# A change to a kernel

A Trainium2 kernel in raw Bass. Each change is traced through the code before it is run; then its result is given, and at the end why.

## The inputs

From the reference program:

~~~python
kernel_name = 'mk_decoder_preln_d1_seqx_r8_5bb291'
~~~

The reference program's inputs, by name, type and shape:

~~~text
x: float32 [8, 256, 128]
ctx_1024: float32 [8, 256, 128]
L0_attn_norm_w: float32 [128]
L0_attn_Wq: float32 [128, 1024]
L0_attn_Wkv: float32 [128, 2048]
L0_attn_Wout: float32 [1024, 128]
L0_attn_Wg: float32 [128, 16]
L0_ffn_Wg: float32 [128, 12]
L0_ffn_Wup: float32 [12, 128, 512]
L0_ffn_bup: float32 [12, 512]
L0_ffn_Wdown: float32 [12, 512, 128]
L0_ffn_bdown: float32 [12, 128]
~~~

## The kernel

This version passes the check below. Parts that the changes do not touch are left out, as marked.

~~~python
from contextlib import ExitStack
import numpy as np
import concourse.bass as bass
from concourse import mybir
F32 = mybir.dt.float32
BF16 = mybir.dt.bfloat16
I32 = mybir.dt.int32
ALU = mybir.AluOpType
ACT = mybir.ActivationFunctionType
AX = mybir.AxisListType
P = 128
B, S, D = 8, 256, 128
T = S // P
NT = B * T
H, DH = 16, 64
PAIRS = H // 2
VW = DH + 1
BLOCKS = 3
RH, RD = 16, 8
HALF = RH * RD * RD // 2
E, HID, TOPK = 12, 512, 3
HC = HID // P
CHUNK = 512
SCALE = DH ** -0.5
NEG = -3.0e38
FOUND = 3.0e38
LN_EPS = 1e-5
RMS_EPS = float(np.finfo(np.float32).eps)
MAGIC = float(0x5F3759DF)
MAX8 = 8
LGW = E + MAX8
def retention_tables():
    half = RD // 2
# ... lines 34 to 40 left out
    sign = np.tile([-1.0, 1.0], half)
# ... lines 42 to 47 left out
def bc(ap, dim, n):
    shape = list(ap.shape)
    return ap.unsqueeze(dim).broadcast_to(shape[:dim] + [n] + shape[dim:])
def decoder(nc, x, ctx, norm_w, wq, wkv, wout, wg, f_wg, f_wup, f_bup, f_wdown, f_bdown, tables, out):
    with ExitStack() as stack:
        def sb(name, shape, dt=F32):
            return stack.enter_context(nc.sbuf_tensor(name, shape, dt))
        def bank(name):
            return stack.enter_context(nc.psum_tensor(name, [P, 512], F32))
        def sem(name):
            return stack.enter_context(nc.semaphore(name))
# ... lines 59 to 96 left out
        pT = sb("pT", [P, 2, 2, BLOCKS * P])
# ... lines 98 to 100 left out
        oT = sb("oT", [P, PAIRS, T, P])
        x1b = sb("x1b", [P, T, D])
        x2b = sb("x2b", [P, T, D])
# ... lines 104 to 109 left out
        ctx_b = sb("ctx_b", [P, T, D])
        kq1 = sb("kq1", [P, T, D])
        kq2 = sb("kq2", [P, T, D])
        kt = sb("kt", [P, T, D])
        qt = sb("qt", [P, T, D])
        kv = sb("kv", [P, T, 2, HALF])
        prod = sb("prod", [P, HALF])
        ret = sb("ret", [P, T, D])
        lg = sb("lg", [P, T, LGW])
        top = sb("top", [P, T, MAX8])
        pick = sb("pick", [P, T, MAX8])
        rep = sb("rep", [P, T, LGW])
        hit = sb("hit", [P, T, E])
# ... lines 123 to 135 left out
        zb = bank("zb")
        tb = [bank("tb_a"), bank("tb_b")]
        ob = bank("ob")
        xb = bank("xb")
        pair_bank = [s1, [zb, ob]]
        ld_x, ld_w, ld_wo, ld_c, ld_ctx, stored = (
            sem(n) for n in ("ld_x", "ld_w", "ld_wo", "ld_c", "ld_ctx", "stored"))
        ld_e = [sem("ld_e_even"), sem("ld_e_odd")]
        consts = sem("consts")
        consts_v = sem("consts_v")
        pw_T, pw_A, aw_T, aw_A = sem("pw_T"), sem("pw_A"), sem("aw_T"), sem("aw_A")
        stat1 = sem("stat1")
        pe_S, pe_T, pe_PV, pe_OT, pe_Z, pe_XT, pe_G, pe_V, pe_OUT, pe_RET, pe_XN, pe_LG = (
            sem(n) for n in ("pe_S", "pe_T", "pe_PV", "pe_OT", "pe_Z", "pe_XT", "pe_G", "pe_V", "pe_OUT",
                             "pe_RET", "pe_XN", "pe_LG"))
        v_nm, v_PT, v_norm, v_oT, v_V, v_x1, v_xn2, v_ret, v_x2, v_xn3, v_lg, v_dl, v_cw, v_xrn, v_chain = (
            sem(n) for n in ("v_nm", "v_PT", "v_norm", "v_oT", "v_V", "v_x1", "v_xn2", "v_ret", "v_x2", "v_xn3",
                             "v_lg", "v_dl", "v_cw", "v_xrn", "v_chain"))
        a_P, a_z, a_PT, a_V, a_xT, a_ge, a_xn3T, a_el = (
            sem(n) for n in ("a_P", "a_z", "a_PT", "a_V", "a_xT", "a_ge", "a_xn3T", "a_el"))
        p_kv, p_q, p_keep, p_chain = (sem(n) for n in ("p_kv", "p_q", "p_keep", "p_chain"))
        f_bias, f_cT, f_cs, f_b, f_acc, f_up, f_gelu, f_dn, f_sum = (
            sem(n) for n in ("f_bias", "f_cT", "f_cs", "f_b", "f_acc", "f_up", "f_gelu", "f_dn", "f_sum"))
        def at(b, per, k):
            if isinstance(b, tuple):
                return b[0] * per + (b[1] * per + k)
            return b * per + k
        def wait(eng, s, value):
            if not isinstance(value, int) or value > 0:
                eng.wait_ge(s, value)
        def back(b):
            return (b[0], b[1] - 1) if isinstance(b, tuple) else b - 1
        def tile_of(b, t):
            return (b[0] * T + (b[1] * T + t)) if isinstance(b, tuple) else b * T + t
        def lagged(cur, prev, s, lag):
            b = cur if s >= lag else prev
            if b is None:
                return None
            return b, (s - lag) % PAIRS
        block = stack.enter_context(nc.Block())
        @block.sync
        def _(sp):
            sp.dma_start(x_all[:, :, :], x.rearrange("b (t p) d -> p (b t) d", p=P)).then_inc(ld_x, 16)
            sp.dma_start(wq_sb[:, :], wq).then_inc(ld_w, 16)
            sp.dma_start(wkv_sb[:, :], wkv).then_inc(ld_w, 16)
            sp.dma_start(normw_sb[:, :], norm_w.rearrange("(p a) -> p a", a=1)).then_inc(ld_c, 16)
            sp.dma_start(tab[:, :, :, :], tables).then_inc(ld_c, 16)
            sp.dma_start(wg_sb[:, :], wg).then_inc(ld_c, 16)
            sp.dma_start(ctx_b[:, :, :], ctx[0].rearrange("(t p) d -> p t d", p=P)).then_inc(ld_ctx, 16)
            sp.dma_start(wout_sb[:, :, :], wout.rearrange("(c p) d -> p c d", p=P)).then_inc(ld_wo, 16)
            sp.dma_start(fwg_sb[:, :], f_wg).then_inc(ld_wo, 16)
            sp.dma_start(bdown_sb[:, :], f_bdown).then_inc(ld_wo, 16)
            sp.dma_start(bup_rows[:, :], f_bup.rearrange("e (c p) -> (e c) p", p=P)).then_inc(ld_wo, 16)
            for e in range(2):
                sp.dma_start(wup_sb[:, e, :], f_wup[e]).then_inc(ld_e[e], 16)
                sp.dma_start(wdn_sb[:, e, :, :], f_wdown[e].rearrange("(c p) d -> p c d", p=P)).then_inc(ld_e[e], 16)
            ctx_v = ctx.rearrange("b (t p) d -> b p t d", p=P)
            with sp.Fori(0, B - 1) as i:
                sp.wait_ge(p_kv, i + 1)
                sp.dma_start(ctx_b[:, :, :], ctx_v[bass.ds(i + 1, 1)].rearrange("a p t d -> p (a t) d")).then_inc(ld_ctx, 16)
            up_v = f_wup
            dn_v = f_wdown.rearrange("e (c p) d -> e p c d", p=P)
            with sp.Fori(0, E // 2 - 1) as i:
                for e in range(2):
                    sp.wait_ge(f_dn, i * (2 * NT) + (e + 1) * NT)
                    sp.dma_start(wup_sb[:, e, :], up_v[bass.ds(i * 2 + (e + 2), 1)].rearrange("a p n -> p (a n)")).then_inc(ld_e[e], 16)
                    sp.dma_start(wdn_sb[:, e, :, :], dn_v[bass.ds(i * 2 + (e + 2), 1)].rearrange("a p c d -> p (a c) d")).then_inc(ld_e[e], 16)
            sp.wait_ge(f_sum, E * NT)
            sp.dma_start(out.rearrange("b (t p) d -> p (b t) d", p=P), x_all[:, :, :]).then_inc(stored, 16)
            sp.wait_ge(stored, 16)
        @block.gpsimd
        def _(pool):
            pool.memset(ident[:, :], 0.0).then_inc(p_chain, 1)
            pool.memset(ident16[:, :], 0.0).then_inc(p_chain, 1)
            pool.memset(mask16[:, :, :], 0.0).then_inc(p_chain, 1)
            pool.memset(tri[:, :], 1.0).then_inc(p_chain, 1)
            pool.wait_ge(p_chain, 4)
            for m in (ident, ident16):
                pool.affine_select(out=m[:, :], in_=m[:, :], compare_op=ALU.not_equal, fill=1.0, base=0,
                                   pattern=[[-1, P]], channel_multiplier=1).then_inc(consts, 1)
            pool.affine_select(out=mask16[:, :, :], in_=mask16[:, :, :], compare_op=ALU.is_ge, fill=NEG, base=0,
                               pattern=[[0, 2], [-1, P]], channel_multiplier=1).then_inc(consts, 1)
            pool.affine_select(out=tri[:, :], in_=tri[:, :], compare_op=ALU.is_ge, fill=0.0, base=0,
                               pattern=[[1, P]], channel_multiplier=-1).then_inc(consts, 1)
            pool.wait_ge(ld_c, 48)
            LINKS = 3 + 1 + 3
            BASE = 4
            def rotate(b, link0, src, dst, which):
                c, s = tab[:, 2 * which], tab[:, 2 * which + 1]
                def pairs(a):
                    return a.rearrange("p t (n two) -> p t n two", two=2)
                pool.tensor_tensor(kq1[:, :, :], src[:, :, :], c, ALU.mult).then_inc(p_chain, 1)
                for a, o in ((0, 1), (1, 0)):
                    pool.tensor_tensor(pairs(kq2[:, :, :])[:, :, :, a], pairs(src[:, :, :])[:, :, :, o],
                                       pairs(s)[:, :, :, a], ALU.mult).then_inc(p_chain, 1)
                pool.wait_ge(p_chain, at(b, LINKS, BASE + link0 + 3))
                return pool.tensor_tensor(dst[:, :, :], kq1[:, :, :], kq2[:, :, :], ALU.add)
            def outer(b):
                pool.wait_ge(ld_ctx, at(b, 16, 16))
                wait(pool, pe_RET, at(b, 4, 0))
                rotate(b, 0, ctx_b, kt, 1).then_inc(p_chain, 1)
                pool.wait_ge(p_chain, at(b, LINKS, BASE + 4))
                for t in range(T):
                    k = kt[:, t, :].rearrange("p (h d) -> p h d", h=RH)
                    v = ctx_b[:, t, :].rearrange("p (h e) -> p h e", h=RH)
                    o = kv[:, t, :, :].rearrange("p a (h d e) -> p (a h) d e", d=RD, e=RD)
                    ins = pool.tensor_tensor(o, bc(k, 3, RD), bc(v, 2, RD), ALU.mult)
                ins.then_inc(p_kv, 1)
            def queries(b):
                pool.wait_ge(v_xn2, at(b, 1, 1))
                rotate(b, 4, xn2, qt, 0).then_inc(p_q, 1)
            def keep(b):
                pool.wait_ge(v_x2, at(b, 1, 1))
                pool.tensor_copy(x_all[:, bass.ds(tile_of(b, 0), T), :], x2b[:, :, :])
                pool.wait_ge(a_xn3T, at(b, 1, 1))
                pool.tensor_copy(xn3T_all[:, bass.ds(tile_of(b, 0) * P, S)], xn3T[:, :])
                pool.wait_ge(v_cw, at(b, 1, 1))
                pool.tensor_copy(cw_all[:, bass.ds(tile_of(b, 0), T), :], cwb[:, :, :]).then_inc(p_keep, 1)
            outer(0)
            with pool.Fori(0, B - 1) as i:
                queries((i, 0))
                outer((i, 1))
                keep((i, 0))
            queries(B - 1)
            keep(B - 1)
        @block.scalar
        def _(act):
            for s in range(PAIRS):
                act.wait_ge(pw_T, s + 1)
                act.activation(wT[:, s % 2, :, :].rearrange("p a d -> p (a d)"), tb[s % 2][:, 0:2 * P], ACT.Copy).then_inc(aw_T, 1)
                act.wait_ge(pw_A, s + 1)
                for h in range(2):
                    ins = act.activation(a_sb[:, 2 * s + h, :], pair_bank[s % 2][h][:, 0:P], ACT.Copy)
                ins.then_inc(aw_A, 1)
            act.wait_ge(pw_A, PAIRS + 1)
            act.activation(bup_sb[:, :, :].rearrange("p e c -> p (e c)"), s0[:, 0:E * HC], ACT.Copy).then_inc(aw_A, 1)
            act.wait_ge(ld_c, 48)
            def xT_out(b):
                act.wait_ge(pe_XT, at(b, 1, 1))
                act.activation(xT[:, :], zb[:, 0:S], ACT.Copy, scale=normw_sb[:, 0:1]).then_inc(a_xT, 1)
            def z_out(b, s):
                act.wait_ge(pe_Z, at(b, PAIRS, s + 1))
                act.activation(z_sb[:, :, :].rearrange("p h j -> p (h j)"), zb[:, :], ACT.Copy).then_inc(a_z, 1)
            def probs(b, s):
                act.wait_ge(v_nm, at(b, PAIRS, s + 1))
                w = s % 2
                for h in range(2):
                    act.activation(p_sb[:, w, h, 0:P], s0[:, h * P:(h + 1) * P], ACT.Exp,
                                   bias=nmx[:, w, 0, h:h + 1], scale=SCALE)
                    ins = act.activation(p_sb[:, w, h, P:3 * P], s1[w][:, h * S:(h + 1) * S], ACT.Exp,
                                         bias=nmx[:, w, 1, h:h + 1], scale=SCALE)
                ins.then_inc(a_P, 1)
            def pT_out(b, s):
                act.wait_ge(pe_T, at(b, PAIRS, s + 1))
                act.activation(pT[:, s % 2, 1, :], tb[1][:, 0:BLOCKS * P], ACT.Copy).then_inc(a_PT, 1)
            def v_out(b, n, src, t, half):
                act.wait_ge(pe_V, at(b, 4, n))
                act.activation(v_sb[:, t, half * 8:half * 8 + 8, 0:DH], src[:, :].rearrange("p (h d) -> p h d", h=8), ACT.Copy).then_inc(a_V, 1)
            def step(cur, prev, nxt, s):
                if cur is not None and nxt is not None and s == PAIRS - 1:
                    xT_out(nxt)
                if (w := lagged(cur, prev, s, 1)) and (cur is not None or s < 1):
                    pT_out(*w)
                if cur is not None:
                    probs(cur, s)
                    if s + 1 < PAIRS:
                        z_out(cur, s + 1)
                    elif nxt is not None:
                        z_out(nxt, 0)
                    if s == 0:
                        act.wait_ge(pe_G, at(cur, 1, 1))
                        act.activation(gexp[:, :, :].rearrange("p t h -> p (t h)"), xb[:, 32:32 + T * H], ACT.Exp, scale=-1.0).then_inc(a_ge, 1)
                    if s == 1:
                        v_out(cur, 1, xb, 0, 0)
                        v_out(cur, 4, tb[1], 1, 0)
                if prev is not None:
                    if s == 6:
                        act.wait_ge(pe_XN, at(prev, 1, 1))
                        wait(act, p_keep, at(prev, 1, 0))
                        act.activation(xn3T[:, :], xb[:, 0:S], ACT.Copy).then_inc(a_xn3T, 1)
                    if s == 7:
                        act.wait_ge(v_dl, at(prev, 1, 1))
                        act.activation(el[:, :, :], dl[:, :, :], ACT.Exp).then_inc(a_el, 1)
            xT_out(0)
            z_out(0, 0)
# ... lines 321 to 330 left out
            with act.Fori(0, E // 2) as i:
                for e in range(2):
                    act.activation(bup_now[:, e, :], bup_sb[:, bass.ds(i * 2 + e, 1), :].rearrange("p a c -> p (a c)"), ACT.Copy).then_inc(f_bias, 1)
                    act.wait_ge(f_bias, i * 2 + (e + 1))
                    for c in range(NT * P // CHUNK):
# ... lines 336 to 341 left out
        def _(pe):
# ... lines 343 to 362 left out
            pe.transpose(s0[:, 0:E * HC], bup_rows[:, :], ident[0:E * HC, 0:E * HC]).then_inc(pw_A, 1)
            pe.wait_ge(aw_A, PAIRS + 1)
            def x_T(b):
                pe.wait_ge(v_xrn, at(b, 1, 1))
                if b != 0:
                    pe.wait_ge(a_z, at(back(b), PAIRS, PAIRS))
                    pe.wait_ge(v_oT, at(back(b), PAIRS, PAIRS - 4))
                for t in range(T):
                    ins = pe.transpose(zb[:, t * P:(t + 1) * P], xrn[:, t, :], ident[:, :])
                ins.then_inc(pe_XT, 1)
            def z_of(b, s, turned):
                wait(pe, v_oT, turned)
                if s == 0:
                    pe.wait_ge(a_xT, at(b, 1, 1))
                wait(pe, a_z, at(b, PAIRS, s))
                if s == 3:
                    pe.wait_ge(v_V, at(b, 2, 1))
                for h in range(2):
                    ins = pe.matmul(zb[:, h * S:(h + 1) * S], a_sb[:, 2 * s + h, :], xT[:, :], start=True, stop=True)
                ins.then_inc(pe_Z, 1)
            def scores(b, s):
                pe.wait_ge(a_z, at(b, PAIRS, s + 1))
                wait(pe, a_P, at(b, PAIRS, s - 1))
                w = s % 2
                zz = z_sb[:, :, :]
                s1v = s1[w][:, :].rearrange("p (h j) -> p h j", h=2)
                s0v = s0[:, 0:S].rearrange("p (h j) -> p h j", h=2)
                pe.matmul(s1v, xT[:, P:2 * P], zz, start=True, stop=False, skip_group_check=True)
                pe.matmul(s1v[:, :, P:2 * P], ident16[:, :], mask16[:, :, :], start=False, stop=True, skip_group_check=True)
                wait(pe, a_P, at(b, PAIRS, s))
                pe.matmul(s0v, xT[:, 0:P], zz[:, :, 0:P], start=True, stop=False, skip_group_check=True)
                pe.matmul(s0v, ident16[:, :], mask16[:, :, :], start=False, stop=True, skip_group_check=True).then_inc(pe_S, 1)
            def turn(b, s):
                pe.wait_ge(a_P, at(b, PAIRS, s + 1))
                wait(pe, v_PT, at(b, PAIRS, s))
                wait(pe, a_PT, at(b, PAIRS, s))
                if s == 1:
                    pe.wait_ge(v_V, at(b, 2, 2))
                    pe.wait_ge(a_V, at(b, 2, 2))
                for h in range(2):
                    for k in range(BLOCKS):
                        ins = pe.transpose(tb[h][:, k * P:(k + 1) * P], p_sb[:, s % 2, h, k * P:(k + 1) * P], ident[:, :])
                ins.then_inc(pe_T, 1)
            def weigh(b, s):
                pe.wait_ge(v_PT, at(b, PAIRS, s + 1))
                pe.wait_ge(a_PT, at(b, PAIRS, s + 1))
                wait(pe, v_norm, at(b, PAIRS, s))
                if s == 0:
                    pe.wait_ge(v_V, at(b, 2, 2))
                    pe.wait_ge(a_V, at(b, 2, 2))
                for h in range(2):
                    for qt_, blocks in ((0, (0,)), (1, (1, 2))):
                        for n, k in enumerate(blocks):
                            c = (qt_ * 2 + h) * VW
                            ins = pe.matmul(ob[:, c:c + VW], pT[:, s % 2, h, k * P:(k + 1) * P],
                                            v_sb[:, n, 2 * s + h, :], start=(n == 0), stop=(n == len(blocks) - 1))
                ins.then_inc(pe_PV, 1)
            def o_turn(b, s, z_out_of):
                pe.wait_ge(v_norm, at(b, PAIRS, s + 1))
                wait(pe, a_z, z_out_of)
                wait(pe, v_oT, at(b, PAIRS, s))
                for t in range(T):
                    ins = pe.transpose(zb[:, t * P:(t + 1) * P], o_sb[:, s % 2, t, :], ident[:, :])
                ins.then_inc(pe_OT, 1)
            def gates(b, prev):
                if prev is not None:
                    pe.wait_ge(v_nm, at(b, PAIRS, 1))
                for t in range(T):
                    ins = pe.matmul(xb[:, 32 + t * H:32 + (t + 1) * H], xT[:, t * P:(t + 1) * P], wg_sb[:, :], start=True, stop=True)
                ins.then_inc(pe_G, 1)
            def values(b, prev):
                pe.wait_ge(a_ge, at(b, 1, 1))
                plan = ((xb, 0, 0), (zb, 1, 1), (tb[0], 0, 1), (tb[1], 1, 0))
                for n, (dst, t, half) in enumerate(plan):
                    if n == 1:
                        pe.wait_ge(a_z, at(b, PAIRS, 3))
                        if prev is not None:
                            pe.wait_ge(v_oT, at(prev, PAIRS, 7))
                    if n == 2:
                        pe.wait_ge(v_PT, at(b, PAIRS, 1))
                        pe.wait_ge(a_PT, at(b, PAIRS, 1))
                    o = H * DH + half * 512
                    pe.matmul(dst[:, :], xT[:, t * P:(t + 1) * P], wkv_sb[:, o:o + 512], start=True, stop=True).then_inc(pe_V, 1)
            def project(b):
                pe.wait_ge(v_oT, at(b, PAIRS, PAIRS))
                for t in range(T):
                    for s in range(PAIRS):
                        ins = pe.matmul(xb[:, t * P:(t + 1) * P], oT[:, s, t, :], wout_sb[:, s, :], start=(s == 0), stop=(s == PAIRS - 1))
                ins.then_inc(pe_OUT, 1)
            def state(b, t, half):
                n = 2 * t + half
                if n == 0:
                    pe.wait_ge(v_x1, at(b, 1, 1))
                    pe.wait_ge(p_kv, at(b, 1, 1))
                else:
                    pe.wait_ge(v_ret, at(b, 4, n))
                if t:
                    pe.matmul(xb[:, :], ones[:, :], kv[:, 0, half, :], start=True, stop=False)
                pe.matmul(xb[:, :], tri[:, :], kv[:, t, half, :], start=(t == 0), stop=True).then_inc(pe_RET, 1)
            def ffn_in(b):
                pe.wait_ge(v_xn3, at(b, 1, 1))
                pe.wait_ge(v_ret, at(b, 4, 4))
                for t in range(T):
                    ins = pe.transpose(xb[:, t * P:(t + 1) * P], xn3[:, t, :], ident[:, :])
                ins.then_inc(pe_XN, 1)
            def logits(b):
                pe.wait_ge(a_xn3T, at(b, 1, 1))
                for t in range(T):
                    ins = pe.matmul(xb[:, t * E:(t + 1) * E], xn3T[:, t * P:(t + 1) * P], fwg_sb[:, :], start=True, stop=True)
                ins.then_inc(pe_LG, 1)
# ... lines 473 to 519 left out
            for s in range(PAIRS):
                step(None, B - 1, None, s)
            pe.wait_ge(p_keep, B)
            for n in range(NT):
                if n >= 2:
# ... lines 525 to 527 left out
                if n >= 2:
                    pe.wait_ge(f_acc, n - 1)
                pe.matmul(tb[n % 2][:, 0:P], cwT[:, n % 2, :], bdown_sb[:, :], start=True, stop=True).then_inc(f_b, 1)
            pe.wait_ge(f_acc, NT)
            nch = NT * P // CHUNK
            ups = s1 + tb
            downs = [zb, ob]
            with pe.Fori(0, E // 2) as i:
                for e in range(2):
                    pe.wait_ge(ld_e[e], i * 32 + 32)
                    for c in range(nch):
                        g = e * nch + c
                        def up(c, g):
                            for n in range(HC):
                                if isinstance(g, int):
                                    pe.wait_ge(f_gelu, i * (2 * nch * HC) + ((g - 1) * HC + n + 1)) if g > 0 else None
                                pe.matmul(ups[n][:, :], wup_sb[:, e, n * P:(n + 1) * P],
                                          xn3T_all[:, c * CHUNK:(c + 1) * CHUNK], start=True, stop=True).then_inc(f_up, 1)
# ... lines 546 to 559 left out
        def _(dve):
            dve.memset(ones[:, :], 1.0).then_inc(consts_v, 1)
            dve.memset(v_sb[:, :, :, DH:VW], 1.0).then_inc(consts_v, 1)
            dve.memset(lg[:, :, E:LGW], NEG).then_inc(consts_v, 1)
            dve.memset(pick[:, :, TOPK:MAX8], NEG).then_inc(consts_v, 1)
            def rsqrt(link, out_, val, n):
                y, a, t = nwy[:, 0:n], nwa[:, 0:n], nwt[:, 0:n]
                link(dve.tensor_single_scalar(t.bitcast(I32), val.bitcast(I32), 1, ALU.logical_shift_right))
                link(dve.tensor_scalar(y.bitcast(I32), t.bitcast(I32), -1.0, MAGIC, ALU.mult, ALU.add))
                for k in range(4):
                    link(dve.scalar_tensor_tensor(a, y, -0.5, y, ALU.mult, ALU.mult))
                    link(dve.scalar_tensor_tensor(t, a, 1.0, val, ALU.mult, ALU.mult))
                    link(dve.scalar_tensor_tensor(y if k < 3 else out_, t, 1.5, y, ALU.add, ALU.mult))
            n1 = [0]
            def link1(ins):
                n1[0] += 1
                ins.then_inc(stat1, 1)
                dve.wait_ge(stat1, n1[0])
            dve.wait_ge(ld_x, 16)
# ... lines 579 to 583 left out
            link1(ins)
            link1(dve.tensor_scalar(r_ln[:, :], mv[:, :, 1], LN_EPS, None, ALU.add))
            rsqrt(link1, r_ln[:, :], r_ln[:, :], NT)
            link1(dve.tensor_tensor(ms[:, :], r_ln[:, :], r_ln[:, :], ALU.mult))
            link1(dve.tensor_tensor(rs1[:, :], ms[:, :], mv[:, :, 1], ALU.mult))
            link1(dve.tensor_scalar(ms[:, :], rs1[:, :], RMS_EPS, None, ALU.add))
            rsqrt(link1, ms[:, :], ms[:, :], NT)
            link1(dve.tensor_tensor(rs1[:, :], ms[:, :], r_ln[:, :], ALU.mult))
            FIRST, CHAIN = 22, 71
            seen = [0]
            def chain(b):
                def link(ins, carry=False):
                    seen[0] += 1
                    ins.then_inc(v_chain, 1)
                    count = seen[0] if b == 0 else at(back(b), CHAIN, FIRST + seen[0])
                    dve.wait_ge(v_chain, count)
                    if carry:
                        dve.memset(spare[:, :], 0.0)
                return link
            def norm_in(b):
                wait(dve, pe_XT, at(b, 1, 0))
                for t in range(T):
                    n = tile_of(b, t)
                    ins = dve.tensor_scalar(xrn[:, t, :], x_all[:, bass.ds(n, 1), :].rearrange("p a d -> p (a d)"),
                                            mv[:, bass.ds(n, 1), 0], rs1[:, bass.ds(n, 1)], ALU.subtract, ALU.mult)
                ins.then_inc(v_xrn, 1)
            def maxima(b, s, link):
                dve.wait_ge(pe_S, at(b, PAIRS, s + 1))
                w = s % 2
                dve.tensor_reduce(mx[:, w, 0, :], s0[:, 0:S].rearrange("p (h j) -> p h j", h=2), AX.X, ALU.max)
                link(dve.tensor_reduce(mx[:, w, 1, :], s1[w][:, :].rearrange("p (h j) -> p h j", h=2), AX.X, ALU.max))
                dve.tensor_scalar(nmx[:, w, :, :], mx[:, w, :, :], -SCALE, None, ALU.mult).then_inc(v_nm, 1)
            def pT_out(b, s):
                dve.wait_ge(pe_T, at(b, PAIRS, s + 1))
                dve.tensor_copy(pT[:, s % 2, 0, :], tb[0][:, 0:BLOCKS * P]).then_inc(v_PT, 1)
            def normalise(b, s, link):
                if s == 0:
                    dve.wait_ge(a_ge, at(b, 1, 1))
                    link(dve.tensor_scalar(gate1[:, :, :], gexp[:, :, :], 1.0, None, ALU.add))
                    link(dve.reciprocal(gate[:, :, :], gate1[:, :, :]))
                dve.wait_ge(pe_PV, at(b, PAIRS, s + 1))
                o = ob[:, 0:4 * VW].rearrange("p (t h v) -> p t h v", t=T, h=2)
                link(dve.reciprocal(rr[:, :, :], o[:, :, :, DH]))
                link(dve.tensor_tensor(rg[:, :, :], rr[:, :, :], gate[:, :, 2 * s:2 * s + 2], ALU.mult))
                dve.tensor_tensor(o_sb[:, s % 2, :, :].rearrange("p t (h v) -> p t h v", h=2), o[:, :, :, 0:DH],
                                  bc(rg[:, :, :], 3, DH), ALU.mult).then_inc(v_norm, 1)
            def oT_out(b, s):
                dve.wait_ge(pe_OT, at(b, PAIRS, s + 1))
                dve.tensor_copy(oT[:, s, :, :].rearrange("p t i -> p (t i)"), zb[:, 0:S]).then_inc(v_oT, 1)
            def v_out(b, n, src, t, half):
                dve.wait_ge(pe_V, at(b, 4, n))
                dve.tensor_copy(v_sb[:, t, half * 8:half * 8 + 8, 0:DH], src[:, :].rearrange("p (h d) -> p h d", h=8)).then_inc(v_V, 1)
            def layernorm(link, src, dst):
                for t in range(T):
                    ins = dve.bn_stats(bst[:, t, :], src[:, t, :])
                link(ins, carry=True)
                for t in range(T):
                    ins = dve.bn_aggr(bmv[:, t, :], bst[:, t, :])
                link(ins)
                link(dve.tensor_scalar(brs[:, :], bmv[:, :, 1], LN_EPS, None, ALU.add))
                rsqrt(link, brs[:, :], brs[:, :], T)
                for t in range(T):
                    ins = dve.tensor_scalar(dst[:, t, :], src[:, t, :], bmv[:, t, 0:1], brs[:, t:t + 1], ALU.subtract, ALU.mult)
                return ins
            def first_residual(b, link):
                dve.wait_ge(pe_OUT, at(b, 1, 1))
                ins = dve.tensor_tensor(x1b[:, :, :], x_all[:, bass.ds(tile_of(b, 0), T), :],
                                        xb[:, 0:S].rearrange("p (t d) -> p t d", t=T), ALU.add)
                ins.then_inc(v_x1, 1)
                dve.wait_ge(v_x1, at(b, 1, 1))
                layernorm(link, x1b, xn2).then_inc(v_xn2, 1)
            def read_state(b, t, half, link):
                dve.wait_ge(pe_RET, at(b, 4, 2 * t + half + 1))
                if t == 0 and half == 0:
                    dve.wait_ge(p_q, at(b, 1, 1))
                q = qt[:, t, half * 64:(half + 1) * 64].rearrange("p (h d) -> p h d", h=8)
                dve.tensor_tensor(prod[:, :].rearrange("p (h e d) -> p h e d", h=8, e=RD),
                                  xb[:, :].rearrange("p (h d e) -> p h e d", h=8, d=RD),
                                  bc(q, 2, RD), ALU.mult).then_inc(v_ret, 1)
                dve.wait_ge(v_ret, at(b, 4, 2 * t + half + 1))
                link(dve.tensor_reduce(ret[:, t, half * 64:(half + 1) * 64], prod[:, :].rearrange("p (n d) -> p n d", d=RD), AX.X, ALU.add))
            def second_residual(b, link):
                wait(dve, p_keep, at(b, 1, 0))
                dve.tensor_tensor(x2b[:, :, :], x1b[:, :, :], ret[:, :, :], ALU.add).then_inc(v_x2, 1)
                dve.wait_ge(v_x2, at(b, 1, 1))
                layernorm(link, x2b, xn3).then_inc(v_xn3, 1)
            def route_a(b, link):
                dve.wait_ge(pe_LG, at(b, 1, 1))
                dve.tensor_copy(lg[:, :, 0:E], xb[:, 0:T * E].rearrange("p (t e) -> p t e", t=T)).then_inc(v_lg, 1)
                dve.wait_ge(consts_v, 4)
                dve.wait_ge(v_lg, at(b, 1, 1))
                for t in range(T):
                    ins = dve.max(top[:, t, :], lg[:, t, :])
                link(ins)
                dve.tensor_tensor(dl[:, :, :], lg[:, :, 0:E], bc(top[:, :, 0], 2, E), ALU.subtract).then_inc(v_dl, 1)
                link(dve.tensor_copy(pick[:, :, 0:TOPK], top[:, :, 0:TOPK]), carry=True)
                for t in range(T):
                    ins = dve.match_replace(rep[:, t, :], pick[:, t, :], lg[:, t, :], FOUND)
                link(ins)
                link(dve.tensor_single_scalar(hit[:, :, :], rep[:, :, 0:E], FOUND, ALU.is_equal))
            def route_b(b, link):
                dve.wait_ge(a_el, at(b, 1, 1))
                wait(dve, p_keep, at(b, 1, 0))
                link(dve.tensor_tensor(hit[:, :, :], hit[:, :, :], el[:, :, :], ALU.mult))
                link(dve.tensor_reduce(es[:, :], hit[:, :, :], AX.X, ALU.add))
                link(dve.reciprocal(er[:, :], es[:, :]))
                dve.tensor_tensor(cwb[:, :, :], hit[:, :, :], bc(er[:, :], 2, E), ALU.mult).then_inc(v_cw, 1)
            def step(cur, prev, s):
                link = chain(cur if cur is not None else prev + 1)
                if cur is not None:
                    maxima(cur, s, link)
                if prev is not None and s == 7:
                    route_a(prev, link)
                if (w := lagged(cur, prev, s, 1)) and (cur is not None or s < 1):
                    pT_out(*w)
                if (w := lagged(cur, prev, s, 2)) and (cur is not None or s < 2):
                    normalise(*w, link)
                if (w := lagged(cur, prev, s, 3)) and (cur is not None or s < 3):
                    oT_out(*w)
                if cur is not None and s == 1:
                    v_out(cur, 2, zb, 1, 1)
                    v_out(cur, 3, tb[0], 0, 1)
                if prev is not None:
                    if s == 3:
                        first_residual(prev, link)
                    if s in (4, 5):
                        read_state(prev, s - 4, 0, link)
                        read_state(prev, s - 4, 1, link)
                    if s == 5:
                        second_residual(prev, link)
                    if s == 7:
                        route_b(prev, link)
            def batch(cur, prev, nxt):
                seen[0] = 0
                for s in range(PAIRS):
                    step(cur, prev, s)
                    if s == 6 and nxt is not None:
                        norm_in(nxt)
                assert cur is None or seen[0] == (FIRST if prev is None else CHAIN), seen
            norm_in(0)
            batch(0, None, 1)
# ... lines 725 to 727 left out
            batch(None, B - 1, None)
            dve.wait_ge(p_keep, B)
            for n in range(NT):
                dve.wait_ge(f_cT, n + 1)
# ... lines 732 to 734 left out
                dve.wait_ge(f_b, n + 1)
                dve.tensor_tensor(x_all[:, n, :], x_all[:, n, :], tb[n % 2][:, 0:P], ALU.add).then_inc(f_acc, 1)
            dve.wait_ge(f_acc, NT)
            with dve.Fori(0, E // 2) as i:
                for e in range(2):
                    for c in range(NT * P // CHUNK):
                        g = e * 4 + c
                        for t in range(CHUNK // P):
# ... lines 743 to 748 left out
                            dve.scalar_tensor_tensor(x_all[:, n, :], (zb, ob)[c % 2][:, t * P:(t + 1) * P],
                                                     cw_all[:, n, bass.ds(i * 2 + e, 1)], x_all[:, n, :],
                                                     ALU.mult, ALU.add).then_inc(f_sum, 1)
                dve.wait_ge(f_sum, i * (2 * NT) + 2 * NT)
_INS = ['x', 'ctx_1024', 'L0_attn_norm_w', 'L0_attn_Wq', 'L0_attn_Wkv', 'L0_attn_Wout', 'L0_attn_Wg', 'L0_ffn_Wg',
        'L0_ffn_Wup', 'L0_ffn_bup', 'L0_ffn_Wdown', 'L0_ffn_bdown']
def kernel(**inputs):
# ... lines 756 to 762 left out
    for name, a in arrays.items():
        args.append(nc.dram_tensor(name, a.shape, mybir.dt.from_np(a.dtype), kind="ExternalInput").ap())
    args.append(nc.dram_tensor("out_0", (B, S, D), F32, kind="ExternalOutput").ap())
# ... lines 766 to 769 left out
~~~

## The check

Each version is built for the chip and then run in the instruction-level simulator with its race detector on. The run must end, and the outputs must be finite and agree with the reference within bounds. A version can fail by a data race, a semaphore race, a deadlock, NaN or inf, wrong values, a read of memory that it has not written, or a refusal by the build. The simulator fills memory that was never written with NaN and refuses most reads of bytes that still belong to an earlier tile.

## Change 1, to the kernel above

~~~diff
--- before.py
+++ after.py
@@ -113,6 +113,8 @@
         kt = sb("kt", [P, T, D])
         qt = sb("qt", [P, T, D])
         kv = sb("kv", [P, T, 2, HALF])
+        sum4 = sb("sum4", [P, HALF // RD, 4])
+        sum2 = sb("sum2", [P, HALF // RD, 2])
         prod = sb("prod", [P, HALF])
         ret = sb("ret", [P, T, D])
         lg = sb("lg", [P, T, LGW])
@@ -148,12 +150,13 @@
         pe_S, pe_T, pe_PV, pe_OT, pe_Z, pe_XT, pe_G, pe_V, pe_OUT, pe_RET, pe_XN, pe_LG = (
             sem(n) for n in ("pe_S", "pe_T", "pe_PV", "pe_OT", "pe_Z", "pe_XT", "pe_G", "pe_V", "pe_OUT",
                              "pe_RET", "pe_XN", "pe_LG"))
-        v_nm, v_PT, v_norm, v_oT, v_V, v_x1, v_xn2, v_ret, v_x2, v_xn3, v_lg, v_dl, v_cw, v_xrn, v_chain = (
-            sem(n) for n in ("v_nm", "v_PT", "v_norm", "v_oT", "v_V", "v_x1", "v_xn2", "v_ret", "v_x2", "v_xn3",
+        v_nm, v_norm, v_V, v_x1, v_xn2, v_ret, v_xn3, v_lg, v_dl, v_cw, v_xrn, v_chain = (
+            sem(n) for n in ("v_nm", "v_norm", "v_V", "v_x1", "v_xn2", "v_ret", "v_xn3",
                              "v_lg", "v_dl", "v_cw", "v_xrn", "v_chain"))
-        a_P, a_z, a_PT, a_V, a_xT, a_ge, a_xn3T, a_el = (
-            sem(n) for n in ("a_P", "a_z", "a_PT", "a_V", "a_xT", "a_ge", "a_xn3T", "a_el"))
-        p_kv, p_q, p_keep, p_chain = (sem(n) for n in ("p_kv", "p_q", "p_keep", "p_chain"))
+        a_P, a_z, a_PT, a_oT, a_V, a_xT, a_ge, a_xn3T, a_el = (
+            sem(n) for n in ("a_P", "a_z", "a_PT", "a_oT", "a_V", "a_xT", "a_ge", "a_xn3T", "a_el"))
+        p_kv, p_q, p_sum, p_ret, p_x2, p_keep, p_chain = (
+            sem(n) for n in ("p_kv", "p_q", "p_sum", "p_ret", "p_x2", "p_keep", "p_chain"))
         f_bias, f_cT, f_cs, f_b, f_acc, f_up, f_gelu, f_dn, f_sum = (
             sem(n) for n in ("f_bias", "f_cT", "f_cs", "f_b", "f_acc", "f_up", "f_gelu", "f_dn", "f_sum"))
         def at(b, per, k):
@@ -241,11 +244,24 @@
                     o = kv[:, t, :, :].rearrange("p a (h d e) -> p (a h) d e", d=RD, e=RD)
                     ins = pool.tensor_tensor(o, bc(k, 3, RD), bc(v, 2, RD), ALU.mult)
                 ins.then_inc(p_kv, 1)
+            def retained(b):
+                for t in range(T):
+                    for half in range(2):
+                        pool.wait_ge(v_ret, at(b, 4, 2 * t + half + 1))
+                        n = 2 * (2 * t + half)
+                        q4, q2 = sum4[:, :, :], sum2[:, :, :]
+                        pr = prod[:, :].rearrange("p (n d) -> p n d", d=RD)
+                        pool.tensor_tensor(q4, pr[:, :, 0:4], pr[:, :, 4:8], ALU.add).then_inc(p_sum, 1)
+                        pool.wait_ge(p_sum, at(b, 8, n + 1))
+                        pool.tensor_tensor(q2, q4[:, :, 0:2], q4[:, :, 2:4], ALU.add).then_inc(p_sum, 1)
+                        pool.wait_ge(p_sum, at(b, 8, n + 2))
+                        pool.tensor_tensor(ret[:, t, half * 64:(half + 1) * 64], q2[:, :, 0], q2[:, :, 1], ALU.add).then_inc(p_ret, 1)
+                pool.wait_ge(p_ret, at(b, 4, 4))
+                pool.tensor_tensor(x2b[:, :, :], x1b[:, :, :], ret[:, :, :], ALU.add).then_inc(p_x2, 1)
             def queries(b):
                 pool.wait_ge(v_xn2, at(b, 1, 1))
                 rotate(b, 4, xn2, qt, 0).then_inc(p_q, 1)
             def keep(b):
-                pool.wait_ge(v_x2, at(b, 1, 1))
                 pool.tensor_copy(x_all[:, bass.ds(tile_of(b, 0), T), :], x2b[:, :, :])
                 pool.wait_ge(a_xn3T, at(b, 1, 1))
                 pool.tensor_copy(xn3T_all[:, bass.ds(tile_of(b, 0) * P, S)], xn3T[:, :])
@@ -254,9 +270,11 @@
             outer(0)
             with pool.Fori(0, B - 1) as i:
                 queries((i, 0))
+                retained((i, 0))
                 outer((i, 1))
                 keep((i, 0))
             queries(B - 1)
+            retained(B - 1)
             keep(B - 1)
         @block.scalar
         def _(act):
@@ -287,7 +305,12 @@
                 ins.then_inc(a_P, 1)
             def pT_out(b, s):
                 act.wait_ge(pe_T, at(b, PAIRS, s + 1))
-                act.activation(pT[:, s % 2, 1, :], tb[1][:, 0:BLOCKS * P], ACT.Copy).then_inc(a_PT, 1)
+                for h in range(2):
+                    ins = act.activation(pT[:, s % 2, h, :], tb[h][:, 0:BLOCKS * P], ACT.Copy)
+                ins.then_inc(a_PT, 1)
+            def oT_out(b, s):
+                act.wait_ge(pe_OT, at(b, PAIRS, s + 1))
+                act.activation(oT[:, s, :, :].rearrange("p t i -> p (t i)"), zb[:, 0:S], ACT.Copy).then_inc(a_oT, 1)
             def v_out(b, n, src, t, half):
                 act.wait_ge(pe_V, at(b, 4, n))
                 act.activation(v_sb[:, t, half * 8:half * 8 + 8, 0:DH], src[:, :].rearrange("p (h d) -> p h d", h=8), ACT.Copy).then_inc(a_V, 1)
@@ -297,11 +320,14 @@
                 if (w := lagged(cur, prev, s, 1)) and (cur is not None or s < 1):
                     pT_out(*w)
                 if cur is not None:
-                    probs(cur, s)
                     if s + 1 < PAIRS:
                         z_out(cur, s + 1)
                     elif nxt is not None:
                         z_out(nxt, 0)
+                    probs(cur, s)
+                if (w := lagged(cur, prev, s, 3)) and (cur is not None or s < 3):
+                    oT_out(*w)
+                if cur is not None:
                     if s == 0:
                         act.wait_ge(pe_G, at(cur, 1, 1))
                         act.activation(gexp[:, :, :].rearrange("p t h -> p (t h)"), xb[:, 32:32 + T * H], ACT.Exp, scale=-1.0).then_inc(a_ge, 1)
@@ -366,12 +392,12 @@
                 pe.wait_ge(v_xrn, at(b, 1, 1))
                 if b != 0:
                     pe.wait_ge(a_z, at(back(b), PAIRS, PAIRS))
-                    pe.wait_ge(v_oT, at(back(b), PAIRS, PAIRS - 4))
+                    pe.wait_ge(a_oT, at(back(b), PAIRS, PAIRS - 4))
                 for t in range(T):
                     ins = pe.transpose(zb[:, t * P:(t + 1) * P], xrn[:, t, :], ident[:, :])
                 ins.then_inc(pe_XT, 1)
             def z_of(b, s, turned):
-                wait(pe, v_oT, turned)
+                wait(pe, a_oT, turned)
                 if s == 0:
                     pe.wait_ge(a_xT, at(b, 1, 1))
                 wait(pe, a_z, at(b, PAIRS, s))
@@ -394,7 +420,6 @@
                 pe.matmul(s0v, ident16[:, :], mask16[:, :, :], start=False, stop=True, skip_group_check=True).then_inc(pe_S, 1)
             def turn(b, s):
                 pe.wait_ge(a_P, at(b, PAIRS, s + 1))
-                wait(pe, v_PT, at(b, PAIRS, s))
                 wait(pe, a_PT, at(b, PAIRS, s))
                 if s == 1:
                     pe.wait_ge(v_V, at(b, 2, 2))
@@ -404,7 +429,6 @@
                         ins = pe.transpose(tb[h][:, k * P:(k + 1) * P], p_sb[:, s % 2, h, k * P:(k + 1) * P], ident[:, :])
                 ins.then_inc(pe_T, 1)
             def weigh(b, s):
-                pe.wait_ge(v_PT, at(b, PAIRS, s + 1))
                 pe.wait_ge(a_PT, at(b, PAIRS, s + 1))
                 wait(pe, v_norm, at(b, PAIRS, s))
                 if s == 0:
@@ -420,7 +444,7 @@
             def o_turn(b, s, z_out_of):
                 pe.wait_ge(v_norm, at(b, PAIRS, s + 1))
                 wait(pe, a_z, z_out_of)
-                wait(pe, v_oT, at(b, PAIRS, s))
+                wait(pe, a_oT, at(b, PAIRS, s))
                 for t in range(T):
                     ins = pe.transpose(zb[:, t * P:(t + 1) * P], o_sb[:, s % 2, t, :], ident[:, :])
                 ins.then_inc(pe_OT, 1)
@@ -437,14 +461,13 @@
                     if n == 1:
                         pe.wait_ge(a_z, at(b, PAIRS, 3))
                         if prev is not None:
-                            pe.wait_ge(v_oT, at(prev, PAIRS, 7))
+                            pe.wait_ge(a_oT, at(prev, PAIRS, 7))
                     if n == 2:
-                        pe.wait_ge(v_PT, at(b, PAIRS, 1))
                         pe.wait_ge(a_PT, at(b, PAIRS, 1))
                     o = H * DH + half * 512
                     pe.matmul(dst[:, :], xT[:, t * P:(t + 1) * P], wkv_sb[:, o:o + 512], start=True, stop=True).then_inc(pe_V, 1)
             def project(b):
-                pe.wait_ge(v_oT, at(b, PAIRS, PAIRS))
+                pe.wait_ge(a_oT, at(b, PAIRS, PAIRS))
                 for t in range(T):
                     for s in range(PAIRS):
                         ins = pe.matmul(xb[:, t * P:(t + 1) * P], oT[:, s, t, :], wout_sb[:, s, :], start=(s == 0), stop=(s == PAIRS - 1))
@@ -566,10 +589,10 @@
                 y, a, t = nwy[:, 0:n], nwa[:, 0:n], nwt[:, 0:n]
                 link(dve.tensor_single_scalar(t.bitcast(I32), val.bitcast(I32), 1, ALU.logical_shift_right))
                 link(dve.tensor_scalar(y.bitcast(I32), t.bitcast(I32), -1.0, MAGIC, ALU.mult, ALU.add))
-                for k in range(4):
+                for k in range(3):
                     link(dve.scalar_tensor_tensor(a, y, -0.5, y, ALU.mult, ALU.mult))
                     link(dve.scalar_tensor_tensor(t, a, 1.0, val, ALU.mult, ALU.mult))
-                    link(dve.scalar_tensor_tensor(y if k < 3 else out_, t, 1.5, y, ALU.add, ALU.mult))
+                    link(dve.scalar_tensor_tensor(y if k < 2 else out_, t, 1.5, y, ALU.add, ALU.mult))
             n1 = [0]
             def link1(ins):
                 n1[0] += 1
@@ -589,7 +612,7 @@
             link1(dve.tensor_scalar(ms[:, :], rs1[:, :], RMS_EPS, None, ALU.add))
             rsqrt(link1, ms[:, :], ms[:, :], NT)
             link1(dve.tensor_tensor(rs1[:, :], ms[:, :], r_ln[:, :], ALU.mult))
-            FIRST, CHAIN = 22, 71
+            FIRST, CHAIN = 22, 61
             seen = [0]
             def chain(b):
                 def link(ins, carry=False):
@@ -613,9 +636,6 @@
                 dve.tensor_reduce(mx[:, w, 0, :], s0[:, 0:S].rearrange("p (h j) -> p h j", h=2), AX.X, ALU.max)
                 link(dve.tensor_reduce(mx[:, w, 1, :], s1[w][:, :].rearrange("p (h j) -> p h j", h=2), AX.X, ALU.max))
                 dve.tensor_scalar(nmx[:, w, :, :], mx[:, w, :, :], -SCALE, None, ALU.mult).then_inc(v_nm, 1)
-            def pT_out(b, s):
-                dve.wait_ge(pe_T, at(b, PAIRS, s + 1))
-                dve.tensor_copy(pT[:, s % 2, 0, :], tb[0][:, 0:BLOCKS * P]).then_inc(v_PT, 1)
             def normalise(b, s, link):
                 if s == 0:
                     dve.wait_ge(a_ge, at(b, 1, 1))
@@ -627,9 +647,6 @@
                 link(dve.tensor_tensor(rg[:, :, :], rr[:, :, :], gate[:, :, 2 * s:2 * s + 2], ALU.mult))
                 dve.tensor_tensor(o_sb[:, s % 2, :, :].rearrange("p t (h v) -> p t h v", h=2), o[:, :, :, 0:DH],
                                   bc(rg[:, :, :], 3, DH), ALU.mult).then_inc(v_norm, 1)
-            def oT_out(b, s):
-                dve.wait_ge(pe_OT, at(b, PAIRS, s + 1))
-                dve.tensor_copy(oT[:, s, :, :].rearrange("p t i -> p (t i)"), zb[:, 0:S]).then_inc(v_oT, 1)
             def v_out(b, n, src, t, half):
                 dve.wait_ge(pe_V, at(b, 4, n))
                 dve.tensor_copy(v_sb[:, t, half * 8:half * 8 + 8, 0:DH], src[:, :].rearrange("p (h d) -> p h d", h=8)).then_inc(v_V, 1)
@@ -652,20 +669,19 @@
                 ins.then_inc(v_x1, 1)
                 dve.wait_ge(v_x1, at(b, 1, 1))
                 layernorm(link, x1b, xn2).then_inc(v_xn2, 1)
-            def read_state(b, t, half, link):
-                dve.wait_ge(pe_RET, at(b, 4, 2 * t + half + 1))
-                if t == 0 and half == 0:
+            def read_state(b, t, half):
+                n = 2 * t + half
+                dve.wait_ge(pe_RET, at(b, 4, n + 1))
+                if n == 0:
                     dve.wait_ge(p_q, at(b, 1, 1))
+                else:
+                    dve.wait_ge(p_ret, at(b, 4, n))
                 q = qt[:, t, half * 64:(half + 1) * 64].rearrange("p (h d) -> p h d", h=8)
                 dve.tensor_tensor(prod[:, :].rearrange("p (h e d) -> p h e d", h=8, e=RD),
                                   xb[:, :].rearrange("p (h d e) -> p h e d", h=8, d=RD),
                                   bc(q, 2, RD), ALU.mult).then_inc(v_ret, 1)
-                dve.wait_ge(v_ret, at(b, 4, 2 * t + half + 1))
-                link(dve.tensor_reduce(ret[:, t, half * 64:(half + 1) * 64], prod[:, :].rearrange("p (n d) -> p n d", d=RD), AX.X, ALU.add))
-            def second_residual(b, link):
-                wait(dve, p_keep, at(b, 1, 0))
-                dve.tensor_tensor(x2b[:, :, :], x1b[:, :, :], ret[:, :, :], ALU.add).then_inc(v_x2, 1)
-                dve.wait_ge(v_x2, at(b, 1, 1))
+            def third_layernorm(b, link):
+                dve.wait_ge(p_x2, at(b, 1, 1))
                 layernorm(link, x2b, xn3).then_inc(v_xn3, 1)
             def route_a(b, link):
                 dve.wait_ge(pe_LG, at(b, 1, 1))
@@ -694,12 +710,10 @@
                     maxima(cur, s, link)
                 if prev is not None and s == 7:
                     route_a(prev, link)
-                if (w := lagged(cur, prev, s, 1)) and (cur is not None or s < 1):
-                    pT_out(*w)
+                if prev is not None and s in (4, 5):
+                    read_state(prev, s - 4, 0)
                 if (w := lagged(cur, prev, s, 2)) and (cur is not None or s < 2):
                     normalise(*w, link)
-                if (w := lagged(cur, prev, s, 3)) and (cur is not None or s < 3):
-                    oT_out(*w)
                 if cur is not None and s == 1:
                     v_out(cur, 2, zb, 1, 1)
                     v_out(cur, 3, tb[0], 0, 1)
@@ -707,10 +721,9 @@
                     if s == 3:
                         first_residual(prev, link)
                     if s in (4, 5):
-                        read_state(prev, s - 4, 0, link)
-                        read_state(prev, s - 4, 1, link)
+                        read_state(prev, s - 4, 1)
                     if s == 5:
-                        second_residual(prev, link)
+                        third_layernorm(prev, link)
                     if s == 7:
                         route_b(prev, link)
             def batch(cur, prev, nxt):
~~~

### Trace

1. Hunks in order.
 - New SBUF buffers `sum4` [P,64 or HALF/RD,4] and `sum2`. HALF = 16·8·8/2 = 512, so HALF//RD = 64: 1024 B and 512 B a partition.
 - Semaphores: `v_PT`, `v_oT`, `v_x2` removed; `a_oT`, `p_sum`, `p_ret`, `p_x2` added.
 - Pool: new `retained(b)` reads `prod`, writes `sum4`, `sum2`, `ret`, `x2b`; `keep` loses its `v_x2` wait.
 - Scalar: `pT_out` copies both `tb` banks; new `oT_out` reads `zb`; `z_out` moves before `probs`.
 - PE: waits on `v_oT` become `a_oT`, waits on `v_PT` vanish.
 - Vector: `rsqrt` runs 3 rounds; CHAIN 71→61; `pT_out`, `oT_out`, `second_residual` removed; `read_state` split in two.

2. Chain count. The assert wants seen[0] == 61 in a middle batch. First batch: `maxima` links 8; `normalise` for s=2..7 runs pairs 0..5, 2 links each = 12, plus 2 for the gate = 14. Total 22 = FIRST. Middle batch: maxima 8; normalise 8 pairs·2 + 2 = 18; sum 26. Each layernorm: bn_stats 1, bn_aggr 1, add 1, rsqrt 2 + 3·3 = 11, total 14; two give 28, sum 54. route_a: max, pick, match_replace, hit = 4; route_b 3. Sum 61. Old: rsqrt 14, layernorm 17·2 = 34, +26+7 = 67, plus 4 read_state links = 71. Both agree, and the last batch uses link(prev+1) with the same base.

3. `rsqrt` with three rounds: the recurrence is t = -0.5·y²·val, out = (t+1.5)·y. The magic seed is off by about 3.4%; errors go 1.7e-3, 4.4e-6, then fp32 level. Output aliasing `out_` = `val` (r_ln): the last write comes after the last read of `val`, each linked. At k<2 y is used, k=2 writes `out_`. Values stay.

4. PE waits naming removed semaphores: `v_PT` in turn, weigh, values all dropped; `v_oT` in x_T, z_of, o_turn, values, project all changed. Lines 473-519 (the PE `step`) and 525-527, 546-559 are left out; whether they name `v_oT` cannot be seen, and the diff would have needed to change them. The diff changes no such line, so nothing is assumed broken there.

5. `tb` banks. `turn(b,s)` waits `a_PT` ≥ s, now incremented after the second of two Copy activations. Scalar is strict FIFO, so the second's completion covers the first; the Trainium skill gives ScalarE's queue as strict FIFO. The previous `pT[:, s%2]` readers: weigh(s-2) must be done before pT_out(s). What orders it? pT_out(s) waits pe_T s+1; PE matmuls complete in program order, and weigh(s-2) must precede turn(s) on PE. That was needed for `a_PT`'s half before too; the order lies in the left-out PE step. `values` n=2 (tb[0]) waits `a_PT` ≥ 1, which covers both banks; v_out on Vector reads tb[0], then turn(1) waits v_V ≥ 2. For n=3, tb[1], a_V ≥ 2.

6. `weigh`'s WAR on `ob`: `v_norm`, kept. `oT` WAR: oT_out(b,0) on Scalar overwrites oT[:,0] while project(b-1) might read. Previously Vector's first_residual(prev) at s=3 follows oT_out(cur,0) at s=3 in old order, so the protection came from elsewhere: pe_OT of b pair 0. project(b-1) must be before o_turn(b,0) in PE program order, or it is not. In steps: o_turn lag 3, prev pair 7 handled at s=2, project(prev) at s≥2 or 3; old Vector oT_out(cur,0) at s=3 waited pe_OT alone, the same wait Scalar now makes. Same covering.

7. Scalar order as deadlock. At step s: pT_out(s-1), z_out(s+1), probs(s), oT_out(s-3). z_out(s+1) needs pe_Z s+2. z_of(s+1) on PE waits `turned` of a_oT and a_z ≥ s+1. `turned` is passed from left-out code; zb is shared by z, o_turn and x_T. If PE does scores(s), then z_of(s+1), with turned = the o_turn of s-1's step (pair s-4), done by Scalar oT_out at step s-1, then z_out needs nothing from probs(s). scores(s) waits a_z ≥ s+1 and a_P ≥ s, satisfied by step s-1. But is z_of(s+1) on PE ahead of anything that needs probs(s)? `turn(b,s)` waits a_P ≥ s+1; the old order probs, z_out permitted z_of after turn(s). At s=3, z_of waits v_V ≥ 1: v_out on Vector at s=1 needs pe_V 2, whose `values` n=1 waits a_z ≥ 3 (z_out(2), Scalar step 1). z_out(3) is Scalar step 2, so v_out fits. `o_turn` lag 3 waits `a_z, z_out_of`: issued after z_of(s+1), needs z_out(s+1), then Scalar oT_out(s-3) follows z_out at step s. Consistent.

8. Step 1 on Scalar: z_out(2), probs(1), oT_out(prev,6), v_out(cur,1), v_out(cur,4). `values` n=1 waits a_oT ≥ prev 7 (pair 6), which Scalar gives at s=1 before v_out 1. a_z 3 done before too. n=2 waits a_PT ≥ 1, from pT_out(0) at step 1. Closed. At s=0 the gate wait: `gates` waits v_nm ≥ 1, then pe_G; oT_out(prev,5) before it needs o_turn(prev,5) waiting v_norm of pair 5 of prev: Vector normalise(prev,6) occurs at s=0, pair 5 at step 7. Fine.

9. x_T at step 7: Scalar's xT_out(nxt) comes first in step 7 and PE x_T waits a_oT ≥ PAIRS-4 = 4 (pair 3, Scalar step 6) and a_z ≥ 8 (z_out(7), step 6). Closed. xT_out writes xT while scores(7), waiting on xT, might read; unchanged waits. z_out(nxt,0) at step 7 now precedes probs(7). It overwrites `z_sb`, read by scores(7). pe_Z for nxt 0 follows z_of(nxt,0) in PE order; if scores(7) were issued after, it would need a_z 8 and xT. Generally, does z_out(s+1) overwrite z_sb before scores(s) ends? Formerly probs(s) waited v_nm s+1, hence pe_S s+1, before z_out(s+1) wrote. Now z_out(s+1) waits only pe_Z ≥ s+2. z_sb is a single buffer ("z_sb[:, :, :]"). If PE issues scores(s) before z_of(s+1), PE in-order completion gives pe_Z after pe_S's reads. If z_of(s+1) is issued first, z_of waits a_z ≥ s+1 just as scores(s) does, and a race is possible. PE step is left out.

10. That PE order, tested from printed waits. scores(s) waits a_z ≥ s+1; z_of(s+1) waits a_z ≥ s+1 too. `turned` covers o_turn in zb. At s=7, x_T(nxt) needs a_z 8 and z_of(nxt,0) needs a_xT, which overwrites xT used by scores(7): xT_out waits only pe_XT, in old code before probs(7), so scores(7) must precede x_T(nxt) on PE in a passing version. Scores leading each step is therefore supported.

11. Vector and Pool: read_state(prev,0,0) at s=4 waits p_q; qt from queries, then prod, v_ret. Pool retained waits v_ret 1, sums, p_ret 1; Vector's n=1 waits p_ret ≥ 1 before rewriting prod. sum4 WAR: the next round's sum4 write and the prior q2 read are separated by p_sum ≥ n+2. sum2: the next write comes after p_sum ≥ n+1 of the next round, while the prior ret add reading sum2 signals p_ret; the v_ret wait for the next half follows Vector's p_ret wait, so it is closed transitively. Across batches, p_ret ≥ 4 closes it.

12. `x2b`: Pool writes, `keep` copies it to x_all with only p_x2 incremented and no wait. Each Q7 core serves its own 16 partitions and both instructions use the same ones; the skill's hazard is for partitions written by a different core. Does the race detector order same-engine Pool accesses? Yet the code elsewhere waits: `pool.wait_ge(p_sum, ...)` and `p_ret` between same-partition Pool instructions. In `keep`, however, for b < B-1, `outer((i,1))` sits between and waits on ld_ctx, pe_RET ≥ 4, p_chain, none of which is p_x2. But its p_chain waits cover later Pool instructions of the in-order queue: waiting for kq2's completion implies the earlier x2b add completed. For B-1, retained is followed directly by `keep`: x2b is written, then read with no wait at all. The skill's Bass rule says same-engine waits are often required because of deep pipelines.

13. Is that last pair unordered? The old Pool had a comparable printed pair? `outer` ends kv, then queries; no dependent pair without a wait is printed: memset→affine_select waits p_chain, kq→dst waits p_chain, kt→kv waits p_chain 4. Every same-engine RAW on Pool is guarded except x2b→x_all in the final `keep(B - 1)`. Vector likewise links every RAW. The removed `v_x2` wait was what guarded that read, and no `p_x2` wait took its place on Pool.

14. Other x2b accesses: Vector layernorm reads after p_x2; the next batch's x2b write follows keep and v_ret, with v_cw after v_xn3. `x1b` rewrite at the next batch follows p_x2. The `p_keep` wait dropped with second_residual is replaced by Pool order: keep's reads precede, and p_ret completes in between. PSUM xb: v_ret is still waited by state.

15. Forecast. Deadlock, build counts and PE names close as far as printed. The open access is `pool.tensor_copy(x_all..., x2b...)` directly after the x2b add in the last batch: a read-after-write on one engine without a semaphore, where every other such pair has one. A race report is likely, though same-core partition order could make it legal.

Verdict before the run: it fails with a data race (chance of passing: 27 in 100).

### Result

The version failed with a data race.

~~~text
RaceCondition: Single-core race (core 0)
READ(x2b) without proper synchronization with prior op WRITE(x2b) which is Pool instruction #218, but this READ is only synchronized with Pool instructions through #217.
Prior Instruction I-288 :  PL TensorTensor wait:S[p_ret]>=32 out=[dt.float32@x2b_set:[[256, 128], [1, 256]]] in=[dt.float32@x1b_set:[[256, 128], [1, 256]], dt.float32@ret_set:[[256, 128], [1, 256]]] op=AluOpType.add  update:S[p_x2]++1
Current Instruction I-289 :  PL TensorCopy out=[dt.float32@x_all_set+1792:[[2048, 128], [1, 256]]] in=[dt.float32@x2b_set:[[256, 128], [1, 256]]] 
~~~

## Trying a fix

Steps 12 and 13 found this: I-288 is the x2b add of `retained(B - 1)`, its `p_ret` 32 being 4 times B, and I-289 is the first copy of `keep(B - 1)`. The repair tried here waits for `p_x2`; placed in `keep`, it covers every batch.

~~~diff
--- before.py
+++ after.py
@@ -263,4 +263,5 @@
                 rotate(b, 4, xn2, qt, 0).then_inc(p_q, 1)
             def keep(b):
+                pool.wait_ge(p_x2, at(b, 1, 1))
                 pool.tensor_copy(x_all[:, bass.ds(tile_of(b, 0), T), :], x2b[:, :, :])
                 pool.wait_ge(a_xn3T, at(b, 1, 1))
~~~

The add raises `p_x2` once a batch, so `at(b, 1, 1)` is reached by the add that precedes `keep` on Pool, and the wait cannot deadlock. No count or buffer changes. The risk is a fault hidden behind the first: Scalar's earlier `z_out` against the unprinted PE order, the `x2b` and `ret` rewrites across batches, or the write of `x_all` before later readers. Printed waits appear to cover these. Chance of passing: 77 in 100.

The patched version passed the check.

The run confirms that the wait closes the reported pair; the patched version was not run on a chip. The patch cures the reported fault and keeps every hunk of the change. In the loop `outer((i, 1))` already covered the add through `p_chain`, so the wait matters only in the last batch. "Printed waits appear to cover these" goes too far for `z_out`, whose PE order is left out and was guessed at.

## Why change 1 failed

The deciding rule of the check is that program order on Pool does not order a read after a write: a wait or an explicit drain before the read must show that the write has completed. The writer's semaphore does this, and so does that of a later Pool compute instruction, or one that another engine raises only after waiting for the write. The message shows the checker applying it. In the original kernel Vector wrote `x2b`, and `pool.wait_ge(v_x2, at(b, 1, 1))` in `keep` protected the copy.

On a chip the effect is unclear (not run). Both operands start at partition 0, so each core reads what it wrote itself. The Trainium skill's GPSIMD Engine Reference names stale reads where a different core wrote the partitions; that text alone does not settle whether a core's own write has landed before its next read.

The trace in hindsight. The forecast of the trace was right. Steps 12 and 13 decided it, and they hold: `keep` reads `x2b` "with no wait at all" in the last batch, while `outer` covers the loop trips through `p_chain`. Recounting gives 22 and 61 links, old 71, as step 2 has them. Steps 5, 6, 7, 9 and 10 rest on the left-out PE `step`; step 10 infers that scores lead each step. Step 13's "Vector likewise links every RAW" cannot be checked where lines of the first statistics and of the final loops are left out. The patched version keeps every hunk and passes, so the check raises none of the open doubts on `z_sb`, `oT`, `tb` and the three-round `rsqrt`. The question of same-core order in step 12 is settled for the checker only.

To carry over. When a producer moves onto the engine that already reads its result and the old cross-engine wait is deleted, check that some wait, direct or through other instructions, still orders the reader after the new producer. Check this on the straight-line tail after the loop as well as in the loop, where waits made for other data may already give that order.
